# A change to a kernel

A Trainium2 kernel in raw Bass. Each change is traced through the code before it is run; then its result is given, and at the end why.

## The inputs

From the reference program:

~~~python
kernel_name = 'mk_adaln_ffn_d1_seqx_r4_a2b83c'
_drawn_inputs = setup_inputs
def setup_inputs(seed: int=0):
    np.random.seed(seed)
    _w = jnp.asarray
    def _rec_inputs():
        import jax
        import jax.numpy as jnp
        _rk = jax.random.key(seed)
        x = -7.109e-05 + 0.9999 * jax.random.normal(jax.random.fold_in(_rk, 1), (32, 64, 512), jnp.float32)
        _lenS = 64 - jax.random.randint(jax.random.fold_in(_rk, 7), (32,), 0, max(1, 64 // 4) + 1, jnp.int32)
        _lenS2 = 64 - jax.random.randint(jax.random.fold_in(_rk, 8), (32,), 0, max(1, 64 // 4) + 1, jnp.int32)
        itok_B_1_198 = jax.random.randint(jax.random.fold_in(_rk, 11), (32,), 1, 199, jnp.int32)
        return (x, itok_B_1_198)
    x, itok_B_1_198 = _rec_inputs()
    def _L0_cond_setup():
        import jax, jax.numpy as jnp
        import numpy as np
        B, C, T = (128, 64, 512)
        S, D = (200, 64)
        key = jax.random.key(seed)
        k1, k2, k3 = jax.random.split(key, 3)
        x = jax.random.normal(k1, (B, C, T), dtype=jnp.float32)
        conditions = jax.random.randint(k2, (B,), 0, S, dtype=jnp.int64)
        weights = jax.random.normal(k3, (S, C, D), dtype=jnp.float32) / jnp.sqrt(jnp.float32(C))
        return {'x': x, 'conditions': conditions, 'weights': weights}
    _L0_cond_all = _L0_cond_setup()
    _L0_cond_in = {k: v for k, v in _L0_cond_all.items() if k in ('weights',)}
    del _L0_cond_all
    def _L0_ffn_setup():
        import jax, jax.numpy as jnp
        import numpy as np
        E = 8
        CAPACITY_FACTOR = 1.25
        B, T, H, I = (4, 256, 512, 352)
        key = jax.random.key(seed)
        k0, k1, k2, k3, k4 = jax.random.split(key, 5)
        x = jax.random.normal(k0, (B, T, H), jnp.float32)
        Wr = jax.random.normal(k1, (E, H), jnp.float32) * 0.02
        Wg = jax.random.normal(k2, (E, I, H), jnp.float32) * 0.02
        Wu = jax.random.normal(k3, (E, I, H), jnp.float32) * 0.02
        Wd = jax.random.normal(k4, (E, H, I), jnp.float32) * 0.02
        return {'x': x, 'Wr': Wr, 'Wg': Wg, 'Wu': Wu, 'Wd': Wd}
    _L0_ffn_all = _L0_ffn_setup()
    _L0_ffn_in = {k: v for k, v in _L0_ffn_all.items() if k in ('Wr', 'Wg', 'Wu', 'Wd')}
    del _L0_ffn_all
    return {'x': x, 'itok_B_1_198': itok_B_1_198, 'L0_cond_weights': _L0_cond_in['weights'], 'L0_ffn_Wr': _L0_ffn_in['Wr'], 'L0_ffn_Wg': _L0_ffn_in['Wg'], 'L0_ffn_Wu': _L0_ffn_in['Wu'], 'L0_ffn_Wd': _L0_ffn_in['Wd']}
def setup_inputs(seed=0):
    import zlib
    import numpy as np
    out = dict(_drawn_inputs(seed))
    spreads = {}
    factors = {'L0_cond_weights': 4.589,
     'L0_ffn_Wr': 5.386,
     'L0_ffn_Wg': 4.656,
     'L0_ffn_Wu': 4.544,
     'L0_ffn_Wd': 4.542}
    for name, (base, spread) in spreads.items():
        noise = np.random.default_rng([zlib.crc32(name.encode()), seed]).standard_normal(out[name].shape)
        drawn = base * np.exp(spread * noise) if base else spread * noise
        out[name] = jnp.asarray(drawn.astype(out[name].dtype))
    for name, factor in factors.items():
        out[name] = (out[name] * factor).astype(out[name].dtype)
    return out
~~~

## The kernel

This version passes the check below. Parts that the changes do not touch are left out, as marked.

~~~python
from contextlib import ExitStack
import concourse.bass as bass
from concourse import mybir
B, C, D, H = 32, 64, 64, 512
N = B * D
S = 200
E, I = 8, 352
TOP = 2
CAP = int(1.25 * (N * TOP / E))
P = 128
TT = N // P
KH = H // P
KI = (I + P - 1) // P
IP = KI * P
IR = I - (KI - 1) * P
TPE = CAP // P
# ... lines 17 to 24 stand in the diff
NU = len(UNIT)
DOWN = UNIT[-1][0]
WC = UNIT[-1][1]
XR = 4
# ... lines 29 to 41 stand in the diff
MIX = P - PART
REST = PART - MIX
SQ = 32
CROSSED = 2
# ... lines 46 to 49 left out
I32 = mybir.dt.int32
U32 = mybir.dt.uint32
U16 = mybir.dt.uint16
# ... lines 53 to 59 stand in the diff
    with ctx:
        def sb(name, shape, dt=F32):
            return ctx.enter_context(nc.sbuf_tensor(name, shape, dt))
# ... lines 63 to 66 left out
        def sem(name):
            return ctx.enter_context(nc.semaphore(name))
        ident = sb("ident", [P, P])
# ... lines 70 to 73 left out
        iota_q = sb("iota_q", [P, P, AQ], F16)
        iota_t = sb("iota_t", [P, NT, A], F16)
# ... lines 76 to 86 stand in the diff
        xrT = sb("xrT", [P, 2, 2 * P])
        xr = sb("xr", [P, TT, E])
        lg = sb("lg", [P, TT, E])
        ex = sb("ex", [P, TT, E])
        sm = sb("sm", [P, TT])
        v8 = sb("v8", [P, TT, 8])
        i8 = sb("i8", [P, TT, 8], U32)
# ... lines 94 to 109 left out
        src_row = sb("src_row", [P, NT], U32)
        dst_row = sb("dst_row", [P, NT], U32)
        src_turn = sb("src_turn", [P, E - CROSSED, BASE], U32)
# ... lines 113 to 120 left out
        gate = sb("gate", [P, TT, E])
# ... lines 122 to 124 left out
        with nc.sbuf_tensor("x_sb", [P, TT, H], F32) as x_sb,                 nc.sbuf_tensor("xf_sb", [P, TT, H], F32) as xf_sb:
# ... lines 126 to 133 left out
        xg = sb("xg", [P, TPE, H])
        y_sb = sb("y_sb", [P, TPE, H])
        squares = sb("squares", [P, H // SQ, BASE, SQ])
        tile_row = slot_i[:, :, :].rearrange("p c a -> p (c a)")[:, 0:NT].bitcast(U32)
        wsel_sb = xf_sb[:, :, :].rearrange("p j h -> p (j h)")[:, TT * H - CP * D:TT * H]
        low_banks = [pb(f"bank{n}") for n in range(4)]
# ... lines 140 to 146 stand in the diff
        ps_rank = bank[7][:, 0:E * A]
        ps_hT, ps_xT, ps_y = bank[7], bank[2], bank[0:2]
# ... lines 149 to 155 left out
        wr_in = sem("wr_in")
        x_in = [sem(f"x_in{m}") for m in range(NM)]
# ... lines 158 to 168 stand in the diff
        xr_ok = sem("xr_ok")
        lg_ps = sem("lg_ps")
        top_ok = sem("top_ok")
        sub_ok = sem("sub_ok")
        gates_ok = sem("gates_ok")
        ex_ok = sem("ex_ok")
        route = sem("route")
        xf_ps = sem("xf_ps")
        xf_ok = sem("xf_ok")
        xf_out = sem("xf_out")
# ... lines 179 to 187 left out
        lists_ok = sem("lists_ok")
        out_init = sem("out_init")
        raw_in = [sem(f"raw_in{u}") for u in range(NU)]
        whi_ok = sem("whi_ok")
        wlo0_ok = sem("wlo0_ok")
# ... lines 193 to 219 left out
        y_last_ok = sem("y_last_ok")
        y_out = [sem(f"y_out{t}") for t in range(TPE)]
# ... lines 222 to 229 stand in the diff
            banks, first = (ps_lg, 0) if b <= LG[2][1] * 2 else (ps_last, LG[3][0] * 2)
            return (banks[:, :, (a - first) // 2 * E:(b - first) // 2 * E]
# ... lines 232 to 234 left out
        def gate_up_banks(s):
            return bank[3:5] if s == 1 else bank[5:7]
# ... lines 237 to 254 left out
        def turned_rows(e, t):
            rows = turn_bank(t)[:, :] if e < CROSSED else xg[:, t, :]
            return rows.rearrange("p (k c) -> p k c", k=KH)
        MIXED, REMAINDER, GATE_0, UP_0, GATE_1, UP_1 = range(6)
        ACC_BANK = (bank[3], bank[4], bank[5], bank[6], bank[3], bank[4])
        ACCS, SILUS, PRODS, HALVES, DOWNS = 7, 5, 4, 4, 6
# ... lines 261 to 283 stand in the diff
                    sp.dma_start(raw[:, a:b], wgu[bass.ds(e, 1), u * P:(u + 1) * P, :]
                                 .rearrange("o p i -> (o p) i")).then_inc(raw_in[u], 16)
                else:
                    full = (KI - 1) * P
                    sp.dma_start(raw[:, a:a + (KI - 1) * H].rearrange("p (c h) -> p c h", c=KI - 1),
                                 wd[bass.ds(e, 1), 0:full, :]
                                 .rearrange("o (c p) h -> p (o c) h", p=P)).then_inc(raw_in[u], 16)
# ... lines 291 to 309 stand in the diff
                load_unit(1, u)
            for t in range(TPE):
                sp.wait_ge(xg_in[t], 16)
            for q in range(TT // XR):
                rows = slice(q * XR * P, (q + 1) * XR * P)
                sp.dma_start(out[rows, :], x[rows, :]).then_inc(out_init, 16)
            sp.dma_start(out[N:N + CAP, :], x[0:CAP, :]).then_inc(out_init, 16)
            def cross(e):
                for a in range(BASE):
                    if a == 0:
                        sp.wait_ge(squares_ok, BASE * (e - CROSSED + 1))
# ... lines 321 to 324 left out
            for e in range(2, E):
                for u in range(NU):
                    if u == KH and e > CROSSED:
                        cross(e)
                    sp.wait_ge(wlo_ok, (e - 2) * NU + u + 1)
# ... lines 330 to 332 left out
            for t in range(TPE):
                sp.wait_ge(y_out[t], 16 * E)
        @block.gpsimd
        def _(pool):
            nc.gpsimd.iota(row_i[:, :], [[0, 1]], base=0,
                           channel_multiplier=1).then_inc(consts, 1)
            nc.gpsimd.memset(ident[:, :], 0.0).then_inc(consts, 1)
            pool.wait_ge(consts, 2)
# ... lines 341 to 357 stand in the diff
            nc.gpsimd.affine_select(out=upper[:, :], in_=upper[:, :], compare_op=ALU.is_ge,
# ... lines 359 to 367 left out
            nc.gpsimd.memset(upper_odd[0:C, C:P], 0.0).then_inc(consts, 1)
            pool.wait_ge(consts, RANKS - 1)
            nc.gpsimd.memset(upper_odd[C:P, 0:C], 1.0).then_inc(consts, 1)
            pool.wait_ge(consts, RANKS)
            for t, pattern, base, step in (
                    (iota_t[:, :, :], [[1, NT], [0, A]], 0, 0),
                    (number[:, :, :], [[0, NT], [0, TOP], [-1, TT]], N, -TT),
                    (iota_q[:, :, :], [[1, P], [0, AQ]], 0, 0),
                    (spare[:, :], [[0, E], [P, TPE]], N - N // TT, 1)):
                nc.gpsimd.iota(t, pattern, base=base, channel_multiplier=step,
# ... lines 378 to 384 stand in the diff
                e, t = n // TPE, n % TPE
                if e > CROSSED and t == BASE:
                    pool.wait_ge(xT_ps, fifth_turns(e - 1))
                elif e > CROSSED:
# ... lines 389 to 393 left out
                rows = src_row[:, n:n + 1]
                if e >= CROSSED and t < BASE:
                    rows = src_turn[:, e - CROSSED, t:t + 1]
                nc.gpsimd.indirect_dma_start(
                    out=xg[:, t, :], out_offset=None, in_=xf_dram[:, :],
                    in_offset=bass.IndirectOffsetOnAxis(ap=rows, axis=0), **filled(n),
                ).then_inc(xg_in[t], 16)
            def gather_gates(n):
# ... lines 402 to 405 left out
                nc.gpsimd.indirect_dma_start(
                    out=gate_g[:, n % TPE, :], out_offset=None, in_=gates_dram[:, :],
                    in_offset=bass.IndirectOffsetOnAxis(ap=src_row[:, n:n + 1], axis=0),
# ... lines 409 to 413 left out
            def gather_prior(t):
                n = NT - TPE + t
                nc.gpsimd.indirect_dma_start(
                    out=prior_rows(t), out_offset=None, in_=out[:, :],
                    in_offset=bass.IndirectOffsetOnAxis(ap=dst_row[:, n:n + 1], axis=0),
                ).then_inc(prior_in[t], 16)
            def store(t):
                n = NT - TPE + t
                pool.wait_ge(y_last_ok, t + 1)
                nc.gpsimd.indirect_dma_start(
                    out=out[:, :], in_=y_sb[:, t, :], in_offset=None,
                    out_offset=bass.IndirectOffsetOnAxis(ap=dst_row[:, n:n + 1], axis=0),
                    **filled(n),
                ).then_inc(y_out[t], 16)
            def scatter(n):
# ... lines 429 to 431 left out
                nc.gpsimd.indirect_dma_start(
                    out=out[:, :], in_=y_sb[:, n % TPE, :], in_offset=None,
                    out_offset=bass.IndirectOffsetOnAxis(ap=dst_row[:, n:n + 1], axis=0),
# ... lines 435 to 442 left out
            pool.wait_ge(lists_ok, 2)
            for n in range(TPE, 2 * TPE):
                gather(n)
            pool.wait_ge(out_init, 16 * (TT // XR + 1))
            pool.wait_ge(lists_ok, 3)
# ... lines 448 to 461 left out
            for t in range(TPE):
# ... lines 463 to 479 stand in the diff
                last = nc.scalar.activation(w[:, half, 0, a:b], raw[:, a:b], ACT.Copy)
                if e > 0 and u < KH:
                    last = nc.scalar.activation(w_rest[:, half, u, 0, :],
                                                raw[:, a + 3 * P:a + 3 * P + REST],
                                                ACT.Copy)
                last.then_inc(whi_ok, 1)
            def exps(h):
# ... lines 487 to 508 stand in the diff
                nc.scalar.activation(xhi[:, x_buffer(s), :], ps_xT[:, :],
                                     ACT.Copy).then_inc(xhi_ok, 1)
            def base_x_high(e, t, n):
                if e < CROSSED:
                    act.wait_ge(xT_ps, e * TPE + t + 1)
                else:
                    act.wait_ge(crossed_in[t], 16 * (e - CROSSED + 1))
                    act.wait_ge(acc_ps, ACCS * (e - 2) + UP_1 + 1)
                nc.scalar.activation(xhi4[:, :, t * P:(t + 1) * P], turned_rows(e, t),
                                     ACT.Copy).then_inc(xhi_ok, n)
            def fifth_x_high(e):
                act.wait_ge(xT_ps, fifth_turns(e))
                nc.scalar.activation(xhi[:, 2, :], ps_xT[:, :], ACT.Copy).then_inc(xhi_ok, 1)
# ... lines 522 to 527 left out
            def first_expert(s, n):
# ... lines 529 to 540 left out
                nc.scalar.activation(hhi[:, x_buffer(s), :], ps_hT[:, 0:IP],
                                     ACT.Copy).then_inc(hhi_ok, n)
# ... lines 543 to 548 left out
            def h_high(c, n):
                source = h4_last if c == KI - 1 else h4
                nc.scalar.activation(hhi4[:, c, :], source[:, :], ACT.Copy).then_inc(hhi4_ok, n)
            def expert(e):
# ... lines 553 to 562 left out
                nc.scalar.activation(h4[0:REST, :], ACC_BANK[REMAINDER][REST:P, :],
                                     ACT.Copy).then_inc(rest_copy, 1)
# ... lines 565 to 579 left out
                def rest(n):
# ... lines 581 to 598 left out
                    if n == 1:
                        act.wait_ge(down_ps, down + 4)
                        nc.scalar.activation(hhi[:, 2, :], ps_hT[:, 0:IP],
                                             ACT.Copy).then_inc(hhi4_ok, 1)
# ... lines 603 to 609 left out
            nc.scalar.activation(g_sb[:, 0:1], ident[:, 0:1], ACT.Silu).then_inc(silu_warm, 1)
# ... lines 611 to 622 left out
        @block.vector
# ... lines 624 to 640 stand in the diff
            chain = [0]
            def link(ins):
# ... lines 643 to 655 stand in the diff
            def xr_sum(m):
                dve.wait_ge(xr_ps, m + 1)
                parts = ps_xr[:, 0:2 * P].rearrange("p (j k c) -> p j c k", j=2, k=KH)
                nc.vector.reduce_sum(xr[:, m * 2:m * 2 + 2, :], parts[:, :, 0:E, :],
                                     AX).then_inc(xr_ok, 1)
            def top_two(g):
                dve.wait_ge(lg_ps, g + 1)
                tiles_of = range(LG[g][0] * 2, LG[g][1] * 2)
                for j in tiles_of:
                    last = nc.vector.max(v8[:, j, :], lg_of(j))
                link(last)
                for j in tiles_of:
                    last = nc.vector.max_index(i8[:, j, :], v8[:, j, :], lg_of(j))
                last.then_inc(top_ok, 1)
                dve.wait_ge(top_ok, g + 1)
            top = i8[:, :, 0:TOP].rearrange("p j c -> p c j")
            def one_hot(h):
                js = slice(h * HALF, (h + 1) * HALF)
                wide = [P, E, TOP, HALF]
                nc.vector.tensor_tensor(
                    oh.rearrange("p e (c j) -> p e c j", c=TOP)[:, :, :, js],
                    iota_e[:, :].unsqueeze(2).unsqueeze(3).broadcast_to(wide),
# ... lines 678 to 692 stand in the diff
                                        v8[:, a:b, 0:1].rearrange("p (j o) e -> p j o e", o=2)
                                        .broadcast_to([P, (b - a) // 2, 2, E]),
                                        ALU.subtract).then_inc(sub_ok, 1)
            def gates(h):
                a, b = ((0, GATED), (GATED, TT))[h]
                dve.wait_ge(ex_ok, h + 1)
                link(nc.vector.reduce_sum(sm[:, a:b], ex[:, a:b, :], AX))
                link(nc.vector.reciprocal(sm[:, a:b], sm[:, a:b]))
# ... lines 701 to 711 stand in the diff
            top_two(3)
# ... lines 713 to 719 stand in the diff
            within = ps_rank.rearrange("p (e a) -> p e a", e=E)
            def flat(t):
                return t[:, :, :].rearrange("p e a -> p (e a)")
            link(nc.vector.tensor_tensor_scan(flat(run), flat(carry),
                                              ps_total, 0.0,
                                              ALU.mult, ALU.add))
            link(nc.vector.tensor_tensor(rk[:, :, :], run[:, :, 0:A], within, ALU.add))
            link(nc.vector.tensor_tensor(rk[:, :, :], rk[:, :, :], oh, ALU.mult))
# ... lines 728 to 744 left out
            nc.vector.tensor_tensor(pick_t[:, :, :], pick_t[:, :, :], number[:, :, :],
                                    ALU.mult).then_inc(what_ok, 1)
            for q in range(A // AQ):
                nc.vector.tensor_tensor(
                    pick_p[:, q, :, :], iota_q[:, :, :],
                    slot_tp[:, 1, q * AQ:(q + 1) * AQ].unsqueeze(1).broadcast_to([P, P, AQ]),
                    ALU.is_equal).then_inc(pick_ok, 1)
            nc.vector.tensor_scalar(more[:, :].unsqueeze(2), run[0:1, :, A:A + 1],
                                    -float((TPE - 1) * P), 0.0,
                                    ALU.add, ALU.max).then_inc(more_ok, 1)
            def w0_low(u):
                a, b = UNIT[u]
# ... lines 757 to 764 stand in the diff
                                    ALU.add).then_inc(lists_ok, 1)
            nc.vector.scalar_tensor_tensor(empty[:, :], got, 0.0, spare[:, :], ALU.is_equal,
                                           ALU.mult)
            dve.wait_ge(lists_ok, 1)
            nc.vector.tensor_scalar(tile_row, src_row[:, :], TT - 1, P.bit_length() - 1,
                                    ALU.bitwise_and, ALU.logical_shift_left)
            nc.vector.tensor_scalar(odd[:, :], src_row[:, :], 1, C.bit_length() - 1,
                                    ALU.bitwise_and, ALU.logical_shift_left)
            link(nc.vector.tensor_scalar(token[:, :], src_row[:, :], TT.bit_length() - 1, None,
                                         ALU.logical_shift_right))
            link(nc.vector.tensor_tensor(token[:, :], token[:, :], odd[:, :], ALU.bitwise_xor))
            link(nc.vector.tensor_tensor(token[:, :], token[:, :], tile_row,
# ... lines 777 to 791 stand in the diff
                nc.vector.tensor_tensor(xlo[:, b, :], ps_xT[:, :], xhi[:, b, :].bitcast(F32),
                                        ALU.subtract).then_inc(xlo_ok, 1)
            def base_x_low(e, t, n):
                dve.wait_ge(xhi_ok, e * TPE + t + 1)
                cols = slice(t * P, (t + 1) * P)
                nc.vector.tensor_tensor(xlo4[:, :, cols], turned_rows(e, t),
                                        xhi4[:, :, cols].bitcast(F32),
                                        ALU.subtract).then_inc(xlo_ok, n)
            def fifth_x_low(e):
                dve.wait_ge(xhi_ok, e * TPE + TPE)
                nc.vector.tensor_tensor(xlo[:, 2, :], ps_xT[:, :], xhi[:, 2, :].bitcast(F32),
                                        ALU.subtract).then_inc(xlo_ok, 1)
            def w_low(u, e):
                a, b = UNIT[u]
                half = e % 2
                dve.wait_ge(whi_ok, e * NU + u + 1)
# ... lines 808 to 820 left out
            def first_expert(s, n):
# ... lines 822 to 833 left out
                nc.vector.tensor_tensor(hlo[:, b, :], ps_hT[:, 0:IP], hhi[:, b, :].bitcast(F32),
                                        ALU.subtract).then_inc(hlo_ok, n)
# ... lines 836 to 838 left out
            def expert(e):
# ... lines 840 to 843 left out
                def turn_squares(t):
                    if e + 1 < E:
                        dve.wait_ge(xg_in[t], 16 * (e + 2))
                        if e + 1 > CROSSED:
                            dve.wait_ge(crossed_in[t], 16 * (e - CROSSED + 1))
# ... lines 849 to 851 left out
                def h_low(c, n):
                    source = h4_last if c == KI - 1 else h4
                    nc.vector.tensor_tensor(hlo4[:, c, :], source[:, :],
                                            hhi4[:, c, :].bitcast(F32),
                                            ALU.subtract).then_inc(hlo4_ok, n)
                def last_y(t, n, count):
# ... lines 858 to 861 left out
                    nc.vector.scalar_tensor_tensor(
                        y_sb[:, t, :], y_bank(e, t)[:, :], gate_g[:, t, e:e + 1],
                        prior_rows(t), ALU.mult, ALU.add).then_inc(y_last_ok, n)
# ... lines 865 to 883 left out
                nc.vector.tensor_tensor(h4[0:REST, :], ACC_BANK[REMAINDER][0:REST, :],
                                        h4[0:REST, :], ALU.add).then_inc(rest_ok, 1)
# ... lines 886 to 890 left out
                nc.vector.tensor_tensor(h4_last[0:PART, :], g_sb[0:PART, :],
                                        ACC_BANK[MIXED][0:PART, :], ALU.mult).then_inc(prod_ok, 1)
# ... lines 893 to 897 left out
                nc.vector.tensor_tensor(h4[:, :], g_sb[:, :], ACC_BANK[UP_0][:, :],
                                        ALU.mult).then_inc(prod_ok, 1)
# ... lines 900 to 902 left out
                def rest(n):
# ... lines 904 to 908 left out
                    nc.vector.tensor_tensor(h4[:, :], g_sb[:, :], ACC_BANK[UP_1][:, :],
                                            ALU.mult).then_inc(prod_ok, n)
# ... lines 911 to 923 left out
                    if n == 1:
                        dve.wait_ge(hhi4_ok, high + HALVES)
                        nc.vector.tensor_tensor(hlo[:, 2, :], ps_hT[:, 0:IP],
                                                hhi[:, 2, :].bitcast(F32),
                                                ALU.subtract).then_inc(hlo4_ok, 1)
# ... lines 929 to 932 left out
                        closing_y(3, 2, 4)
# ... lines 934 to 939 stand in the diff
            def with_fifth():
# ... lines 941 to 943 left out
            for e in range(1, E):
# ... lines 945 to 974 stand in the diff
                    pe.wait_ge(xr_ok, m)
                for j in range(2):
                    last = nc.tensor.transpose(ps_xr[:, j * P:(j + 1) * P],
                                               xrT[:, m % 2, j * P:(j + 1) * P], ident[:, :])
                last.then_inc(xr_ps, 1)
            def quadrants(j):
# ... lines 981 to 992 stand in the diff
                    pe.wait_ge(xr_ok, j // 2 + 1)
                    for rows, cols in quadrants(j):
# ... lines 995 to 1034 stand in the diff
            o = ohp[:, :, :].rearrange("p e a -> p (e a)")
            nc.tensor.matmul(ps_total, ones[:, :], o, start=True, stop=True)
            within = ps_rank.rearrange("p (e a) -> p e a", e=E)
            for o_j, left in enumerate((upper, upper_odd)):
# ... lines 1039 to 1046 stand in the diff
                if a % AQ == 0:
                    pe.wait_ge(pick_ok, a // AQ + 1)
# ... lines 1049 to 1051 left out
            for _ in range(KEEP_WARM):
# ... lines 1053 to 1056 left out
            pe.wait_ge(xf_ok, TT)
# ... lines 1058 to 1105 left out
            def first_down(s, n, cs):
                if 0 in cs:
                    pe.wait_ge(hlo_ok, s + 1)
                    if s == 0:
                        pe.wait_ge(wlo0_ok, NU)
# ... lines 1111 to 1125 left out
                    pe.wait_ge(xlo_ok, s)
                x_turn(0, s, 1, ps_xT)
# ... lines 1128 to 1134 stand in the diff
                    pe.wait_ge(xlo_ok, s + 1)
# ... lines 1136 to 1141 stand in the diff
                    first_turn_h(0, 1)
                else:
# ... lines 1144 to 1152 left out
            def expert(e):
# ... lines 1154 to 1195 left out
                def first_base_downs():
                    pe.wait_ge(wlo_ok, e * NU)
# ... lines 1198 to 1205 left out
                def base_down(t, n):
                    y_bank_free(t)
                    if e + 1 == E and n == 3:
                        for ps, cols in ((y_bank(e, t), LEFT), (bank[3], RIGHT)):
                            down(ps, half, of(hhi4, t), of(hlo4, t), (0, 1, 2), True,
                                 cols).then_inc(down_ps, 1)
# ... lines 1212 to 1214 left out
                pe.wait_ge(wlo_ok, (e - 1) * NU + KH)
# ... lines 1216 to 1223 left out
                def rest(n):
# ... lines 1225 to 1242 left out
                    if n == 1:
# ... lines 1244 to 1246 left out
                        if e + 1 == E:
                            for ps, cols in ((ps, LEFT), (bank[3], RIGHT)):
                                down(ps, half, lambda c: hhi[:, 2, c * P:(c + 1) * P],
                                     lambda c: hlo[:, 2, c * P:(c + 1) * P], (0, 1, 2), True,
                                     cols).then_inc(down_ps, 1)
# ... lines 1252 to 1264 left out
def kernel(x, itok_B_1_198, L0_cond_weights, L0_ffn_Wr, L0_ffn_Wg, L0_ffn_Wu, L0_ffn_Wd):
    import numpy as np
    import concourse.bacc as bacc
# ... lines 1268 to 1276 stand in the diff
        "wgu": np.concatenate([np.asarray(w).transpose(0, 2, 1)[:, :, a:b] for w, a, b in (
            (L0_ffn_Wu, 0, I), (L0_ffn_Wg, 2 * P, I), (L0_ffn_Wg, 0, 2 * P))], axis=2),
        "wd": np.asarray(L0_ffn_Wd).transpose(0, 2, 1),
    }
    arrays["wgu"][CROSSED:] = (arrays["wgu"][CROSSED:].reshape(E - CROSSED, P, KH, 2 * I)
                               .transpose(0, 2, 1, 3).reshape(E - CROSSED, H, 2 * I))
    arrays = {name: np.ascontiguousarray(a) for name, a in arrays.items()}
    nc = bacc.Bacc("TRN2", target_bir_lowering=False, num_devices=1)
    ins = [nc.dram_tensor(name, a.shape, mybir.dt.from_np(a.dtype), kind="ExternalInput").ap()
# ... lines 1286 to 1290 left out
~~~

## The check

Each version is built for the chip and then run in the instruction-level simulator with its race detector on. The run must end, and the outputs must be finite and agree with the reference within bounds. A version can fail by a data race, a semaphore race, a deadlock, NaN or inf, wrong values, a read of memory that it has not written, or a refusal by the build. The simulator fills memory that was never written with NaN and refuses most reads of bytes that still belong to an earlier tile. The race detector takes semaphore waits and drains, with what follows from them, as order. Queue order serves between TensorE's matmuls and transposes, except in the row-tile case below; on another engine it does not order a compute instruction's write after an earlier compute instruction's read, whatever the distance. It also counts as data races, when nothing orders them, two engines on one PSUM bank and 32-partition quadrant, reads included; two matmuls from different row tiles of one tiling mode into one bank and quadrant; and two Pool instructions in which different Q7 cores both read or both write the same 16 partitions, the cores being counted from each operand's start partition. A wait on an engine's compute instruction covers its earlier compute instructions. Most reads of SBUF or PSUM bytes last written under another tensor's name are refused, padding included.

## Change 1, to the kernel above

~~~diff
--- before.py
+++ after.py
@@ -17,8 +17,7 @@
 NT = E * TPE
 A = TOP * TT
 Q = 32
-PLACED = B // 2
-CQ = P // PLACED
+CQ = P // B
 CP = C // CQ
 FAR = 100000
 UNIT = [(k * 2 * I, (k + 1) * 2 * I) for k in range(KH)] + [(KH * 2 * I, KH * 2 * I + KI * H)]
@@ -29,13 +28,14 @@
 NM = TT // 2
 HALF = TT // 2
 AQ = 8
-BEFORE_RANKS = 4
-W0_EARLY = 1
+W0_EARLY = 2
+ROWS_LOADED = (0, 1, 2)
+ROWS_TURNED = (3, 4, 5, 6, 7)
+CONDITIONED = (3, 4, 0, 1, 2, 5, 6, 7)
 LG = ((0, 3), (3, 5), (5, 7), (7, NM))
 GATED = 2 * LG[1][1]
-EARLY_PAIRS = 2
 WARM_UP = 10
-KEEP_WARM = 18
+KEEP_WARM = 28
 BASE = TPE - 1
 WIDE = BASE * P
 PART = I - 2 * P
@@ -53,7 +53,7 @@
 ALU = mybir.AluOpType
 ACT = mybir.ActivationFunctionType
 AX = mybir.AxisListType.X
-def build(nc, x, cond, wcond, wr, wgu, wd, out):
+def build(nc, x, xt, cond, wcond, wr, wgu, wd, out):
     xf_dram = nc.dram_tensor("xf_dram", (N + 1, H), F32, kind="Internal").ap()
     gates_dram = nc.dram_tensor("gates_dram", (N + 1, E), F32, kind="Internal").ap()
     ctx = ExitStack()
@@ -76,11 +76,11 @@
         number = sb("number", [P, NT, A], F16)
         spare = sb("spare", [P, NT])
         carry = sb("carry", [P, E, A + 1])
-        condb = sb("condb", [P, HALF + 1], I32)
+        condb = sb("condb", [P, 1], I32)
         row_i = sb("row_i", [P, 1], I32)
-        part_i = sb("part_i", [P, 2], I32)
-        part = sb("part", [P, 2])
-        cidx = sb("cidx", [P, HALF + 1], U32)
+        part_i = sb("part_i", [P, 1], I32)
+        part = sb("part", [P, 1])
+        cidx = sb("cidx", [P, 1], U32)
         wq = sb("wq", [P, TT, D])
         wr_sb = sb("wr_sb", [P, KH, Q])
         turned_sb = sb("turned_sb", [P, XR, KH, P])
@@ -140,7 +140,8 @@
         ps_lg = pb2("bank4_5")
         ps_last = pb2("bank6_7")
         bank = low_banks + [ps_lg[:, 0, :], ps_lg[:, 1, :], ps_last[:, 0, :], ps_last[:, 1, :]]
-        ps_tT = ps_xf = bank[0:XR]
+        ps_xf = bank[0:XR]
+        xt_sb = x_sb[:, :, :].rearrange("p j (k c) -> p j k c", k=KH)
         ps_xrT, ps_xr = bank[6:8]
         ps_total = bank[6][:, 0:E * (A + 1)]
         ps_slot = bank[6][:, 512 - NT:512]
@@ -158,11 +159,10 @@
         part_ok = sem("part_ok")
         cidx_ok = sem("cidx_ok")
         wsel_in = sem("wsel_in")
-        row_in = [sem(f"row_in{g}") for g in range(len(LG) - 1)]
-        placed = [sem(f"placed{g}") for g in range(1, len(LG))]
-        tT_ps = sem("tT_ps")
-        tT_act_ok = sem("tT_act_ok")
-        tT_dve_ok = sem("tT_dve_ok")
+        placed = [sem(f"placed{g}") for g in range(len(LG))]
+        rows_in = [sem(f"rows_in{m}") for m in ROWS_LOADED]
+        turned_ps = sem("turned_ps")
+        turned_ok = sem("turned_ok")
         xrT_ps = sem("xrT_ps")
         xrT_ok = sem("xrT_ok")
         xr_ps = sem("xr_ps")
@@ -222,8 +222,6 @@
         block = ctx.enter_context(nc.Block())
         x_t = x.rearrange("(j p) h -> p j h", p=P)
         xf_t = xf_dram[0:N, :].rearrange("(p j) h -> p j h", j=TT)
-        TURN_DVE = [1, 2, 5, 6, 9]
-        TURN_ACT = [j for j in range(TT) if j not in TURN_DVE]
         def group_of(j):
             return [g for g, (a, b) in enumerate(LG) if a * 2 <= j < b * 2][0]
         def lg_view(a, b):
@@ -261,23 +259,22 @@
         LEFT, RIGHT = slice(0, H // 2), slice(H // 2, H)
         @block.sync
         def _(sp):
-            def load_x(m):
+            def load_x_turned(m):
+                sp.dma_start(x_sb[:, m * 2:m * 2 + 2, :], xt[m, :, :, :]).then_inc(x_in[m], 16)
+            def load_x_rows(n):
+                m = ROWS_LOADED[n]
                 js = slice(m * 2, m * 2 + 2)
-                sp.dma_start(x_sb[:, js, :], x_t[:, js, :]).then_inc(x_in[m], 16)
+                sp.wait_ge(xrT_ps, m + 1)
+                sp.dma_start(x_sb[:, js, :], x_t[:, js, :]).then_inc(rows_in[n], 16)
             sp.dma_start(condb[:, :], cond[:, :]).then_inc(cond_in, 16)
-            load_x(0)
-            load_x(1)
+            load_x_turned(0)
             sp.dma_start(wr_sb[:, :, :], wr[:, :, :]).then_inc(wr_in, 16)
-            for m in range(2, NM):
-                load_x(m)
+            for m in range(1, NM):
+                load_x_turned(m)
             sp.dma_start(xf_dram[N:N + 1, :], x[0:1, :]).then_inc(xf_out, 16)
             sp.dma_start(gates_dram[N:N + 1, :], x[0:1, 0:E]).then_inc(gates_out, 16)
-            def place(j):
-                sp.dma_start(wq[:, j, :], wsel_sb[(j - HALF) * 2 * CQ:(j - HALF + 1) * 2 * CQ, :]
-                             .rearrange("q (c d) -> q c d", d=D)).then_inc(placed[group_of(j) - 1], 16)
-            sp.wait_ge(wsel_in, 16)
-            for j in range(HALF, TT):
-                place(j)
+            for n in range(len(ROWS_LOADED)):
+                load_x_rows(n)
             def load_unit(e, u):
                 a, b = UNIT[u]
                 if u < KH:
@@ -291,19 +288,17 @@
                     sp.dma_start(raw[0:IR, a + (KI - 1) * H:b], wd[bass.ds(e, 1), full:I, :]
                                  .rearrange("o p h -> (o p) h")).then_inc(raw_in[u], 16)
             sp.wait_ge(pad_ok, 1)
-            for u in range(KH):
+            for u in range(W0_EARLY):
                 load_unit(0, u)
-            for m in range(NM - 1):
-                sp.wait_ge(xf_ok, m * 2 + 2)
+            for n, m in enumerate(CONDITIONED):
+                sp.wait_ge(xf_ok, n * 2 + 2)
                 sp.dma_start(xf_t[:, m * 2:m * 2 + 2, :],
                              xf_sb[:, m * 2:m * 2 + 2, :]).then_inc(xf_out, 16)
-            for j in range(TT - 2, TT):
-                sp.wait_ge(xf_ok, j + 1)
-                sp.dma_start(xf_t[:, j:j + 1, :], xf_sb[:, j:j + 1, :]).then_inc(xf_out, 16)
+            for u in range(W0_EARLY, NU):
+                load_unit(0, u)
             sp.wait_ge(gates_ok, 2)
             sp.dma_start(gates_dram[0:N, :].rearrange("(p j) e -> p j e", j=TT),
                          gate[:, :, :]).then_inc(gates_out, 16)
-            load_unit(0, KH)
             sp.wait_ge(xg_in[0], 16)
             for u in range(NU):
                 sp.wait_ge(wlo0_ok, u + 1)
@@ -341,17 +336,12 @@
             nc.gpsimd.affine_select(out=ident[:, :], in_=ident[:, :], compare_op=ALU.not_equal,
                                     fill=1.0, base=0, pattern=[[-1, P]],
                                     channel_multiplier=1).then_inc(consts, 1)
-            pool.wait_ge(cidx_ok, 2)
+            pool.wait_ge(cidx_ok, 1)
             nc.gpsimd.indirect_dma_start(
                 out=wsel_sb[:, :], out_offset=None,
                 in_=wcond.rearrange("(r c) d -> r (c d)", c=CP),
-                in_offset=bass.IndirectOffsetOnAxis(ap=cidx[:, HALF:HALF + 1], axis=0),
+                in_offset=bass.IndirectOffsetOnAxis(ap=cidx[:, :], axis=0),
             ).then_inc(wsel_in, 16)
-            for j in range(HALF):
-                nc.gpsimd.indirect_dma_start(
-                    out=wq[:, j, :], out_offset=None, in_=wcond[:, :],
-                    in_offset=bass.IndirectOffsetOnAxis(ap=cidx[:, j:j + 1], axis=0),
-                ).then_inc(row_in[group_of(j)], 16)
             nc.gpsimd.memset(ones[:, :], 1.0).then_inc(consts, 1)
             nc.gpsimd.memset(upper[:, :], 1.0).then_inc(consts, 1)
             pool.wait_ge(consts, IDENT + 2)
@@ -378,7 +368,7 @@
                                allow_small_or_imprecise_dtypes=True).then_inc(consts, 1)
             nc.gpsimd.memset(h_sb[:, I:IP], 0.0).then_inc(consts, 1)
             pool.wait_ge(lists_ok, 1)
-            pool.wait_ge(xf_out, 16 * (TT // 2 + 2))
+            pool.wait_ge(xf_out, 16 * (NM + 1))
             def filled(n):
                 return dict(bounds_check=N - 1, oob_is_err=False) if n >= TPE else {}
             def gather(n):
@@ -463,17 +453,20 @@
                 store(t)
         @block.scalar
         def _(act):
-            def xf_copy(n, s):
-                act.wait_ge(xf_ps, n + 1)
-                nc.scalar.activation(xf_sb[:, bass.ds(n, 1), 0:H], ps_xf[s][:, :].unsqueeze(1),
-                                     ACT.Copy).then_inc(xf_ok, 1)
-            for j in TURN_ACT:
-                act.wait_ge(tT_ps, j + 1)
-                if j >= XR:
-                    act.wait_ge(xrT_ps, j // 2 - 1)
-                nc.scalar.activation(turned_sb[:, j % XR, :, :],
-                                     ps_tT[j % XR][:, :].rearrange("p (k c) -> p k c", k=KH),
-                                     ACT.Copy).then_inc(tT_act_ok, 1)
+            act.wait_ge(wsel_in, 16)
+            for j in range(TT):
+                act.dma_start(wq[:, j, :], wsel_sb[j * 2 * CQ:(j + 1) * 2 * CQ, :]
+                              .rearrange("q (c d) -> q c d", d=D)).then_inc(placed[group_of(j)], 16)
+            def xf_copy(m, ring):
+                act.wait_ge(xf_ps, CONDITIONED.index(m) + 1)
+                for o in range(2):
+                    nc.scalar.activation(xf_sb[:, m * 2 + o, :], ps_xf[ring * 2 + o][:, :],
+                                         ACT.Copy).then_inc(xf_ok, 1)
+            def rows_copy(m, ring):
+                for o in range(2):
+                    act.wait_ge(turned_ps, ROWS_TURNED.index(m) * 2 + o + 1)
+                    nc.scalar.activation(x_sb[:, m * 2 + o, :], ps_xf[ring * 2 + o][:, :],
+                                         ACT.Copy).then_inc(turned_ok, 1)
             def w_high(u, half, e):
                 a, b = UNIT[u]
                 act.wait_ge(raw_in[u], (e + 1) * (16 if u < KH else 32))
@@ -487,22 +480,23 @@
                 act.wait_ge(sub_ok, (1, 3)[h])
                 js = (slice(0, GATED), slice(GATED, TT))[h]
                 nc.scalar.activation(ex[:, js, :], lg[:, js, :], ACT.Exp).then_inc(ex_ok, 1)
-            for n in range(2):
-                xf_copy(n, n)
+            rows_copy(3, 0)
+            rows_copy(4, 1)
+            xf_copy(3, 0)
+            xf_copy(4, 1)
+            rows_copy(5, 0)
+            rows_copy(6, 1)
             exps(0)
-            for n in range(2, XR):
-                xf_copy(n, n)
-            for u in range(W0_EARLY):
-                w_high(u, 0, 0)
-            for n in range(XR, XR + 2):
-                xf_copy(n, n - XR)
+            xf_copy(0, 0)
+            xf_copy(1, 1)
+            rows_copy(7, 0)
+            xf_copy(2, 1)
             exps(1)
-            for n in range(XR + 2, 2 * XR):
-                xf_copy(n, n - XR)
-            with act.Fori(2, TT // XR) as i:
-                for s in range(XR):
-                    xf_copy(i * XR + s, s)
-            for u in range(W0_EARLY, KH):
+            xf_copy(5, 0)
+            xf_copy(6, 1)
+            w_high(0, 0, 0)
+            xf_copy(7, 0)
+            for u in range(1, KH):
                 w_high(u, 0, 0)
             def x_high(s):
                 act.wait_ge(xT_ps, s + 1)
@@ -624,17 +618,13 @@
         def _(dve):
             nc.vector.memset(warm[:, :], 0.0).then_inc(warm_clear, 1)
             dve.wait_ge(consts, 1)
-            nc.vector.tensor_scalar(part_i[:, 0:1], row_i[:, :], CQ - 1, None,
+            nc.vector.tensor_scalar(part_i[:, :], row_i[:, :], CQ - 1, None,
                                     ALU.bitwise_and).then_inc(part_ok, 1)
-            nc.vector.tensor_scalar(part_i[:, 1:2], row_i[:, :], C - 1, None,
-                                    ALU.bitwise_and).then_inc(part_ok, 1)
+            dve.wait_ge(part_ok, 1)
+            nc.vector.tensor_copy(part[:, :], part_i[:, :]).then_inc(part_ok, 1)
             dve.wait_ge(part_ok, 2)
-            nc.vector.tensor_copy(part[:, :], part_i[:, :]).then_inc(part_ok, 1)
-            dve.wait_ge(part_ok, 3)
             dve.wait_ge(cond_in, 16)
-            nc.vector.tensor_scalar(cidx[:, HALF:], condb[:, HALF:], float(CQ), part[:, 0:1],
-                                    ALU.mult, ALU.add).then_inc(cidx_ok, 1)
-            nc.vector.tensor_scalar(cidx[:, 0:HALF], condb[:, 0:HALF], float(C), part[:, 1:2],
+            nc.vector.tensor_scalar(cidx[:, :], condb[:, :], float(CQ), part[:, 0:1],
                                     ALU.mult, ALU.add).then_inc(cidx_ok, 1)
             nc.vector.memset(ohp[:, :, 0:1], 0.0).then_inc(oh_clear, 1)
             nc.vector.memset(raw[IR:P, DOWN + (KI - 1) * H:WC], 0.0).then_inc(pad_ok, 1)
@@ -643,13 +633,6 @@
                 chain[0] += 1
                 ins.then_inc(route, 1)
                 dve.wait_ge(route, chain[0])
-            def turn_copy(j):
-                dve.wait_ge(tT_ps, j + 1)
-                if j >= XR:
-                    dve.wait_ge(xrT_ps, j // 2 - 1)
-                nc.vector.tensor_copy(
-                    turned_sb[:, j % XR, :, :],
-                    ps_tT[j % XR][:, :].rearrange("p (k c) -> p k c", k=KH)).then_inc(tT_dve_ok, 1)
             def xrT_copy(m):
                 dve.wait_ge(xrT_ps, m + 1)
                 nc.vector.tensor_copy(xrT[:, m % 2, :], ps_xrT[:, 0:2 * P]).then_inc(xrT_ok, 1)
@@ -678,15 +661,11 @@
                     top[:, :, js].unsqueeze(1).broadcast_to(wide),
                     ALU.is_equal).then_inc(oh_ok, 1)
             for m in range(NM):
-                for j in TURN_DVE:
-                    if j // 2 == m:
-                        turn_copy(j)
+                xrT_copy(m)
                 if m >= 1:
-                    xrT_copy(m - 1)
-                if m >= 2:
-                    xr_sum(m - 2)
-                if m in (6, 7):
-                    top_two(m - 6)
+                    xr_sum(m - 1)
+                if m in (5, 6):
+                    top_two(m - 5)
             def subtract(a, b):
                 nc.vector.tensor_tensor(lg[:, a:b, :].rearrange("p (j o) e -> p j o e", o=2),
                                         lg_view(a, b),
@@ -701,11 +680,8 @@
                 nc.vector.tensor_tensor(gate[:, a:b, :], ex[:, a:b, :],
                                         sm[:, a:b].unsqueeze(2).broadcast_to([P, b - a, E]),
                                         ALU.mult).then_inc(gates_ok, 1)
+            xr_sum(NM - 1)
             subtract(0, GATED)
-            xrT_copy(NM - 1)
-            xr_sum(NM - 2)
-            gates(0)
-            xr_sum(NM - 1)
             dve.wait_ge(consts, RANKS)
             one_hot(0)
             top_two(2)
@@ -713,7 +689,6 @@
             subtract(GATED, LG[3][0] * 2)
             subtract(LG[3][0] * 2, TT)
             one_hot(1)
-            gates(1)
             dve.wait_ge(oh_ok, 2)
             dve.wait_ge(rank_ps, 1)
             dve.wait_ge(consts, CONSTS)
@@ -757,8 +732,8 @@
                 dve.wait_ge(whi_ok, u + 1)
                 nc.vector.tensor_tensor(w[:, 0, 1, a:b], raw[:, a:b], w[:, 0, 0, a:b].bitcast(F32),
                                         ALU.subtract).then_inc(wlo0_ok, 1)
-            for u in range(W0_EARLY):
-                w0_low(u)
+            gates(0)
+            gates(1)
             dve.wait_ge(slot_ps, 1)
             got = ps_slot
             nc.vector.tensor_scalar(src_row[:, :], got, -1.0, float(N), ALU.mult,
@@ -777,15 +752,8 @@
                                          ALU.bitwise_or))
             nc.vector.tensor_tensor(dst_row[:, :], token[:, :], empty[:, :],
                                     ALU.add).then_inc(lists_ok, 1)
-            for u in range(W0_EARLY, KH):
+            for u in range(KH):
                 w0_low(u)
-            by_tile = src_row[:, :].rearrange("p (e t) -> p e t", t=TPE)
-            for a in range(BASE):
-                for t in range(BASE):
-                    last = nc.vector.tensor_copy(
-                        src_turn[a * SQ:(a + 1) * SQ, :, t:t + 1],
-                        by_tile[t * SQ:(t + 1) * SQ, CROSSED:E, a:a + 1])
-            last.then_inc(lists_ok, 1)
             def x_low(s):
                 b = x_buffer(s)
                 dve.wait_ge(xhi_ok, s + 1)
@@ -934,6 +902,13 @@
                 passed_over(dve, e, lambda: rest(1), lambda: rest(2))
             x_low(0)
             w0_low(KH)
+            by_tile = src_row[:, :].rearrange("p (e t) -> p e t", t=TPE)
+            for a in range(BASE):
+                for t in range(BASE):
+                    last = nc.vector.tensor_copy(
+                        src_turn[a * SQ:(a + 1) * SQ, :, t:t + 1],
+                        by_tile[t * SQ:(t + 1) * SQ, CROSSED:E, a:a + 1])
+            last.then_inc(lists_ok, 1)
             dve.wait_ge(more_ok, 1)
             for s in range(BASE - 1):
                 first_expert(s, 1)
@@ -945,30 +920,22 @@
                 expert(e)
         @block.tensor
         def _(pe):
-            def turned(j):
-                if j in TURN_ACT:
-                    pe.wait_ge(tT_act_ok, TURN_ACT.index(j) + 1)
-                else:
-                    pe.wait_ge(tT_dve_ok, TURN_DVE.index(j) + 1)
-            def x_tile_turn(j):
-                pe.wait_ge(x_in[j // 2], 16)
-                if j >= XR:
-                    turned(j - XR)
-                for k in range(KH):
-                    last = nc.tensor.transpose(ps_tT[j % XR][:, k * P:(k + 1) * P],
-                                               x_sb[:, j, k * P:(k + 1) * P], ident[:, :])
-                last.then_inc(tT_ps, 1)
             def router(m):
-                for j in (m * 2, m * 2 + 1):
-                    turned(j)
+                pe.wait_ge(x_in[m], 16)
                 if m >= 1:
                     pe.wait_ge(xrT_ok, m)
-                r = m * 2 % XR
                 for k in range(KH):
                     last = nc.tensor.matmul(ps_xrT[k * Q:(k + 1) * Q, 0:2 * P]
                                             .rearrange("q (j c) -> q j c", j=2), wr_sb[:, k, :],
-                                            turned_sb[:, r:r + 2, k, :], start=True, stop=True)
+                                            xt_sb[:, m * 2:m * 2 + 2, k, :],
+                                            start=True, stop=True)
                 last.then_inc(xrT_ps, 1)
+            def turn_rows(m, ring):
+                for o in range(2):
+                    for k in range(KH):
+                        last = nc.tensor.transpose(ps_xf[ring * 2 + o][:, k * P:(k + 1) * P],
+                                                   xt_sb[:, m * 2 + o, k, :], ident[:, :])
+                    last.then_inc(turned_ps, 1)
             def turn(m):
                 pe.wait_ge(xrT_ok, m + 1)
                 if m >= 1:
@@ -981,12 +948,7 @@
                 low, high = slice(0, C), slice(C, P)
                 return ((low, low), (high, high)) if j % 2 == 0 else ((low, high), (high, low))
             def logits(g):
-                by_rows = [j for j in range(HALF) if group_of(j) == g]
-                by_place = [j for j in range(HALF, TT) if group_of(j) == g]
-                if by_rows:
-                    pe.wait_ge(row_in[g], 16 * len(by_rows))
-                if by_place:
-                    pe.wait_ge(placed[g - 1], 16 * len(by_place))
+                pe.wait_ge(placed[g], 16 * 2 * (LG[g][1] - LG[g][0]))
                 if 0 < g < 3:
                     pe.wait_ge(top_ok, g)
                 for j in range(LG[g][0] * 2, LG[g][1] * 2):
@@ -995,40 +957,47 @@
                         last = nc.tensor.matmul(lg_of(j)[cols, :], wq[rows, j, :], xr[rows, j, :],
                                                 start=True, stop=True)
                 last.then_inc(lg_ps, 1)
-            def condition(j):
-                if j >= XR:
-                    pe.wait_ge(xf_ok, j - XR + 2)
+            def condition(m, ring):
+                pe.wait_ge(placed[group_of(m * 2)], 16 * 2 * (LG[group_of(m * 2)][1]
+                                                              - LG[group_of(m * 2)][0]))
+                if m in ROWS_LOADED:
+                    pe.wait_ge(rows_in[ROWS_LOADED.index(m)], 16)
+                else:
+                    pe.wait_ge(turned_ok, ROWS_TURNED.index(m) * 2 + 2)
                 for q in (0, 1):
-                    for n in (j, j + 1):
-                        rows, cols = quadrants(n)[q]
-                        last = nc.tensor.matmul(ps_xf[n % XR][cols, :], wq[rows, n, :],
-                                                x_sb[rows, n, :], start=True, stop=True)
-                last.then_inc(xf_ps, 2)
+                    for o in range(2):
+                        rows, cols = quadrants(m * 2 + o)[q]
+                        last = nc.tensor.matmul(ps_xf[ring * 2 + o][cols, :], wq[rows, m * 2 + o, :],
+                                                x_sb[rows, m * 2 + o, :], start=True, stop=True)
+                last.then_inc(xf_ps, 1)
             pe.wait_ge(warm_clear, 1)
             for _ in range(WARM_UP):
                 nc.tensor.matmul(bank[4], warm[:, 0:P], warm[:, :], start=True, stop=True)
             pe.wait_ge(consts, IDENT)
-            for m in range(NM):
-                x_tile_turn(m * 2)
-                x_tile_turn(m * 2 + 1)
-                if m == 1:
-                    pe.wait_ge(wr_in, 16)
+            pe.wait_ge(wr_in, 16)
+            for m in range(NM - 1):
+                router(m)
                 if m >= 1:
-                    router(m - 1)
-                if m >= 2:
-                    turn(m - 2)
-                if m in (6, 7):
-                    logits(m - 6)
-            condition(0)
+                    turn(m - 1)
+                if m == 3:
+                    turn_rows(3, 0)
+                if m == 4:
+                    turn_rows(4, 1)
+                if m in (5, 6):
+                    logits(m - 5)
+            pe.wait_ge(turned_ok, 2)
+            condition(3, 0)
             router(NM - 1)
             turn(NM - 2)
-            condition(2)
             turn(NM - 1)
             logits(2)
             logits(3)
-            after = EARLY_PAIRS * 2 + BEFORE_RANKS
-            for j in range(EARLY_PAIRS * 2, after, 2):
-                condition(j)
+            pe.wait_ge(turned_ok, 4)
+            condition(4, 1)
+            pe.wait_ge(xf_ok, 2)
+            turn_rows(5, 0)
+            pe.wait_ge(xf_ok, 4)
+            turn_rows(6, 1)
             pe.wait_ge(consts, RANKS)
             pe.wait_ge(oh_ok, 2)
             pe.wait_ge(oh_clear, 1)
@@ -1039,8 +1008,20 @@
                 last = nc.tensor.matmul(within[:, :, o_j::2], left[:, :], oh[:, :, o_j::2],
                                         start=True, stop=True)
             last.then_inc(rank_ps, 1)
-            for j in range(after, TT, 2):
-                condition(j)
+            pe.wait_ge(turned_ok, 6)
+            condition(0, 0)
+            pe.wait_ge(turned_ok, 8)
+            condition(1, 1)
+            pe.wait_ge(xf_ok, 6)
+            turn_rows(7, 0)
+            pe.wait_ge(xf_ok, 8)
+            condition(2, 1)
+            pe.wait_ge(turned_ok, 10)
+            condition(5, 0)
+            pe.wait_ge(xf_ok, 10)
+            condition(6, 1)
+            pe.wait_ge(xf_ok, 12)
+            condition(7, 0)
             pe.wait_ge(consts, CONSTS)
             pe.wait_ge(what_ok, 1)
             for a in range(A):
@@ -1128,7 +1109,7 @@
             def first_expert(s, n):
                 is_last = s + n == TPE
                 if s == 0:
-                    pe.wait_ge(wlo0_ok, KH)
+                    pe.wait_ge(wlo0_ok, 2)
                 if s != 1:
                     first_gate_up(s, n, (0, 1))
                 if is_last:
@@ -1136,6 +1117,8 @@
                     x_turn(1, 0, n, turn_bank(0))
                 else:
                     first_x_turn(s + 1)
+                if s == 0:
+                    pe.wait_ge(wlo0_ok, KH)
                 first_gate_up(s, n, (2, 3))
                 if s == 0:
                     first_gate_up(1, 1, (0, 1))
@@ -1268,9 +1251,8 @@
     from concourse.bass_utils import run_bass_kernel_spmd
     arrays = {
         "x": np.asarray(x).reshape(B * C, H),
-        "cond": np.concatenate([
-            np.repeat(np.asarray(itok_B_1_198).reshape(TT, 2)[0:HALF].T, C, axis=0),
-            np.repeat(np.asarray(itok_B_1_198).reshape(B, 1)[B - PLACED:], CQ, axis=0)], axis=1),
+        "xt": np.asarray(x).reshape(NM, 2, P, KH, P).transpose(0, 4, 1, 3, 2).reshape(NM, P, 2, H),
+        "cond": np.repeat(np.asarray(itok_B_1_198).reshape(B, 1), CQ, axis=0),
         "wcond": np.asarray(L0_cond_weights).reshape(S * C, D),
         "wr": np.pad(np.asarray(L0_ffn_Wr).T.reshape(KH, P, E).transpose(1, 0, 2),
                      ((0, 0), (0, 0), (0, Q - E))),
~~~

### Trace

1. Diff, in order.
 - Constants: CQ = 128//32 = 4, CP = 16. W0_EARLY = 2. New lists ROWS_LOADED, ROWS_TURNED, CONDITIONED. KEEP_WARM = 28.
 - `build` and `arrays` gain `xt`. `cond` shrinks to [128,1], and `condb`, `part_i`, `part`, `cidx` to one column.
 - `xt_sb` becomes a view of `x_sb`. The tT semaphores go; `rows_in`, `turned_ps`, `turned_ok` come, and `placed` now has four entries.
 - SP: turned loads, row reloads, xf stores per pair, and expert 0's unit loads split.
 - Pool: one gather of `wsel_sb`; the xf_out target becomes 16*(NM+1).
 - ACT: issues the placement DMAs, then `rows_copy` and `xf_copy` over banks 0-3 in two rings.
 - DVE: `turn_copy` removed; `xrT_copy`, `xr_sum`, `top_two` one trip earlier; `subtract(0, GATED)` moved behind `xr_sum(NM - 1)`; gates, w0_low and src_turn moved.
 - PE: `router` reads `xt_sb`; `turn_rows`; `condition` per pair; new order; wlo0_ok split 2 / KH.

2. Layout of `xt`. x becomes (8,2,128,4,128) and is transposed to (m, c, j, k, row), so `xt_sb[:, j, k, :]` holds hidden index k*128+c on partitions and rows on the free axis. `router` formerly read `turned_sb[:, r:r+2, k, :]`, which had the same layout. The shape of `xt[m]` is [128,2,512], matching `x_sb[:, m*2:m*2+2, :]`. The key order x, xt, cond matches `build`.

3. Condition weights. cidx = cond*4 + (p & 3), at most 199*4+3 = 799, below 12800/16 = 800 rows. Each tile takes 8 partitions of 16x64, which makes 128 rows of 64. `wsel_sb` covers the last 1024 columns of xf_sb, that is, tiles 14 and 15. Can `xf_copy(7)` overwrite it too early? That copy waits for xf_ps 8, and PE by then has waited on `placed[g]` for all four groups (6, 4, 4 and 2 DMAs at 16 each). All placements have landed, so the overwrite is ordered.

4. Part chain: part_ok 1, then a copy raising it to 2, then cidx_ok 1, with Pool waiting for 1. These counts agree.

5. x_sb reuse. `load_x_rows(n)` waits for `xrT_ps` m+1, after router(m) has read both tiles. `rows_copy(3)` waits for turned_ps 1 and then 2, and turn_rows(3) follows router(3) on PE; a wait on PE's later instruction covers the earlier reads. `condition` waits for rows_in, or for turned_ok idx*2+2, before reading. Every overwrite here has a wait behind it.

6. Banks 0-3. Ring 0 goes turn 3, cond 3 (turned_ok 2), turn 5 (xf_ok 2), cond 0 (turned_ok 6), turn 7 (xf_ok 6), cond 5 (turned_ok 10), cond 7 (xf_ok 12). Ring 1 goes turn 4, cond 4 (turned_ok 4), turn 6 (xf_ok 4), cond 1 (turned_ok 8), cond 2 (xf_ok 8), cond 6 (xf_ok 10). ACT's order 3,4,0,1,2,5,6,7 gives xf_ok 2,4,6,8,10,12,14,16 in that order. Each bank is released by its reader before the next writer.

7. PE against DVE in the router loop. At m=0: router(0), then DVE `xrT_copy(0)`. At m=5: router(5) needs xrT_ok 5, turn(4) needs xr_ok 4, logits(0) needs xr_ok 3; DVE then runs copy 5, sum 4, top_two(0). At m=6, logits(1) waits for top_ok 1 and xr_ok 5. After the loop: condition(3), router(7), turn(6), turn(7) with xrT_ok 8 and xr_ok 7, then logits(2). Nothing in this loop waits in a circle.

8. Banks 4-5, where `ps_lg` holds groups 0 to 2 in different columns of both banks (`lg_view` picks ps_lg for b up to 14). Question: what separates `subtract(0, GATED)`, a DVE read of ps_lg, from logits(2), which PE writes there for j = 10..13?
 - Before: DVE ran subtract(0, GATED), then `xrT_copy(NM - 1)`, which raises xrT_ok to 8. PE's turn(7) waited for xrT_ok 8 ahead of logits(2), so the wait covered the subtract.
 - After: DVE at m=7 runs `xrT_copy(7)` (xrT_ok 8) and xr_sum(6) (xr_ok 7), then xr_sum(7), then subtract(0, GATED). Both values that turn(7) needs come before the subtract.
 - logits(2) itself waits for placed[2] at 64, for `top_ok` at 2, and for `xr_ok` at j//2+1, which is 6 and then 7. top_ok 2 was raised in trip m=6. All of them precede the subtract.
 - Opposite direction: DVE's last wait before the subtract is xr_ps 8 in xr_sum(7), raised by turn(7), which PE issues before logits(2). It does not wait for lg_ps 3; that wait comes later, in top_two(2).
 So a VectorE read and TensorE writes on banks 4 and 5, over all partitions, have no order either way. The Trainium skill's PSUM page counts such pairs as collisions even at disjoint columns, and says to guard by bank and quadrant. This is a race.

9. logits(3) on ps_last waits for xr_ok 8 before j=14, after both the copy and sum of pair 7, so banks 6-7 are clear of those readers.

10. Remaining moves. xf_out: one row plus eight pair stores is 9 = NM+1. src_turn's third lists_ok increment follows x_low(0) and w0_low(KH); those need gather(0) and the unit KH load, neither shown behind lists_ok 3. Pool's lines between are left out. wlo0_ok 2 covers k 0,1, and KH is waited before k 2,3. exps(0) waits for sub_ok 1; PE reaches turn(7) without needing anything later from ACT than rows_copy(3), so no cycle appears. Further uses of `turned_sb` are not printed.

11. Weighing: data flow, shapes and counts hold. The moved `subtract(0, GATED)` lost its cover from xrT_ok 8, and no other wait replaces it. The pair is unordered on every schedule, early in the run, so the race detector should report PE's logits(2) against DVE's read in banks 4-5.

Verdict before the run: it fails with a data race (chance of passing: 5 in 100).

### Result

The version failed with a data race.

~~~text
PsumBankConflict: PSUM bank conflict (core 0): DVE READ(bank4_5) and the earlier PE WRITE(bank4_5) both use PSUM bank 4, partitions 0-31, and nothing orders them: the earlier instruction is PE instruction #103 and engine DVE is only synchronized with PE instructions through #98.
Prior Instruction I-2657 :  PE Matmult wait:S[xr_ok]>=7 out=[dt.float32@bank4_5_set+48:[[1024, 64], [1, 8]]] in=[dt.float32@xr_set+96:[[128, 64], [1, 8]], dt.float32@wq_set+768:[[1024, 64], [1, 64]]] start_tensor_calc=True stop_tensor_calc=True tile_size=(64, 64) tile_position=(0, 0) 
Current Instruction I-1745 : DVE TensorTensor out=[dt.float32@lg_set:[[128, 128], [1, 80]]] in=[dt.float32@bank4_5_set:[[1024, 128], [8, 5], [512, 2], [1, 8]], dt.float32@v8_set:[[128, 128], [8, 10], [0, 8]]] op=AluOpType.subtract  update:S[sub_ok]++1
~~~

## Trying a fix

Step 8 found this fault. I-1745 is `subtract(0, GATED)`, reading bank4_5 into 80 columns of lg; I-2657 is a `logits(2)` matmul for j = 12, since wq offset 768 is 12*64, with its wait `xr_ok` 7. DVE is synchronized only through PE #98, short of #103. A repair can make `logits(2)` wait for that read, which `sub_ok` 1 announces.

~~~diff
--- before.py
+++ after.py
@@ -952,4 +952,6 @@
                 if 0 < g < 3:
                     pe.wait_ge(top_ok, g)
+                if g == 2:
+                    pe.wait_ge(sub_ok, 1)
                 for j in range(LG[g][0] * 2, LG[g][1] * 2):
                     pe.wait_ge(xr_ok, j // 2 + 1)
~~~

`sub_ok` reaches 1 only when `subtract(0, GATED)` completes, so every `logits(2)` write follows that read. No circle arises: before it DVE needs `xr_ps` 8 from `turn(7)`, issued ahead of `logits(2)`. The later two `sub_ok` increments follow `lg_ps` 3, hence the wait. The run stopped early, so a second fault may be hidden in the moved lists, unit loads or left-out lines; the printed ring and overwrite counts hold, which favours a pass. Chance of passing: 77 in 100.

The patched version passed the check.

The pass confirms that `sub_ok` 1 supplies the missing order and that no second fault showed in the moved lists or unit loads; the patched version was not run on a chip. The patch cures the fault and keeps the change's new order. It gives up the overlap of `logits(2)` with `subtract(0, GATED)`, and `logits(2)` now also comes after `xr_sum(NM - 1)`, which DVE runs before that subtract.

## Why change 1 failed

The deciding rule is from the Trainium skill's PSUM page: two engines on one bank and 32-partition quadrant need an order, even at disjoint columns.

In the passing kernel the subtract stood before `xrT_copy(NM - 1)`, which raised `xrT_ok` to 8, and `turn(7)` awaited that value before `logits(2)`. A chip too would be harmed if the two accesses overlapped in time: that page measures collisions as an error status, with wrong data in most colliding reads.

The trace in hindsight. The verdict before the run was right. Step 8 decided it: it named the pair, the lost `xrT_ok` 8 cover and the missing wait for `lg_ps` 3. The ring counts in step 6 and the loop waits in step 7 recount correctly. Step 10 leaves its `lists_ok` and `turned_sb` points on lines that are left out. The failing run stopped before it could settle them, but the patched version keeps those moves and passed, so no fault there reached the check.

To carry over. When a PSUM access is moved past an instruction whose semaphore let another engine go on, recheck what now orders that access against the other engine's accesses to the same bank and quadrant, even at other columns.
